# A change to a kernel

A Trainium2 kernel in raw Bass. Each change is traced through the code before it is run; then its result is given, and at the end why.

## The inputs

The reference program's inputs, by name, type and shape:

~~~text
L0_attn_x: float32 [8, 256, 128]
L0_attn_wq_sem: float32 [128, 64]
L0_attn_wk_sem: float32 [128, 64]
L0_attn_wq_geo: float32 [128, 64]
L0_attn_wk_geo: float32 [128, 64]
L0_attn_wv: float32 [128, 128]
L0_attn_wo: float32 [128, 128]
L0_attn_k_sem_null: float32 [64]
L0_attn_k_geo_null: float32 [64]
L0_attn_v_null: float32 [128]
L0_ffn_attn_norm_w: float32 [128]
L0_ffn_ffn_norm_w: float32 [128]
L0_ffn_qkv_w: float32 [128, 1536]
L0_ffn_qkv_b: float32 [1536]
L0_ffn_proj_w: float32 [1024, 128]
L0_ffn_proj_b: float32 [128]
L0_ffn_attn_sink: float32 [16]
L0_ffn_gate_w: float32 [128, 32]
L0_ffn_gate_b: float32 [32]
L0_ffn_W_up: float32 [32, 128, 256]
L0_ffn_W_down: float32 [32, 128, 128]
~~~

## The kernel

This version passes the check below. Parts that the changes do not touch are left out, as marked.

~~~python
import math
from contextlib import ExitStack
import numpy as np
import concourse.bass as bass
from concourse import mybir
ACT = mybir.ActivationFunctionType
ALU = mybir.AluOpType
AX = mybir.AxisListType
F32 = mybir.dt.float32
F32R = mybir.dt.float32r
BF16 = mybir.dt.bfloat16
U32 = mybir.dt.uint32
I32 = mybir.dt.int32
BATCH, T, D = 8, 256, 128
P = 128
TILES = BATCH * T // P
TOKENS = BATCH * T
H = 16
G = 4
KV, DH = 4, 64
QB = H * DH // P
# ... lines 22 to 24 left out
E, TOPK, DFF = 32, 4, 128
# ... lines 26 to 28 left out
ROUNDS = BATCH // 2
UNITS = 2 * 2 * 4
REGION = TOKENS + 4 * P
GROUP = 4
NGROUPS = 24
NBLOCKS = GROUP * NGROUPS
# ... lines 35 to 46 stand in the diff
W_PROJ = W_V + KV * DH
W_GATE = W_PROJ + QB * D
# ... lines 49 to 58 left out
T_ID = 8 * T
T_HEAD = T_ID + P
T_IOTA = T_HEAD + H
T_CID = T_IOTA + E
T_PART = T_CID + NBLOCKS
T_BASE = T_PART + 1
T_IOTA16 = T_BASE + E
T_ONE = T_IOTA16 + TILES
T_END = T_ONE + P
B_ID, B_M0, B_M1 = 0, P, P + 512
B_BEFORE = P + 1024
B_UPTO = B_BEFORE + P
B_ONE = B_UPTO + P
B_BASE = B_ONE + P
B_END = B_BASE + E
def shape_constants():
# ... lines 75 to 83 left out
    ffn = rotary(angle, DH ** -0.5, -sign) + rotary(angle, 1.0, -sign)
# ... lines 85 to 91 left out
    iota = np.tile(np.arange(E, dtype=f32), (P, 1))
    blocks = np.tile(np.arange(NBLOCKS, dtype=f32), (P, 1))
    part = np.arange(P, dtype=f32)[:, None]
# ... lines 95 to 101 left out
    before = (query < key).astype(f32)
# ... lines 103 to 110 left out
    def at(self, name, value):
        return self.sems[name], value + self.past[name]
ATTENTION_SIGNALS = dict(
# ... lines 114 to 116 left out
    v_ready=(2, 2), null_ready=(0, 2), scores_full=(8, 8), rowmax=(8, 8), shift_ready=(8, 8), exp_done=(8, 8),
    pT_full=(8, 8), pT_ready=(8, 8), pT1_ready=(4, 4), yraw_ready=(8, 2), y_full=(0, 2), sink_shift=(2, 2),
# ... lines 119 to 128 stand in the diff
FRAME_US, SCORES_US = 5.2, 1.2
HOLD_US = dict(turn_x=(0.6, 1.0), rope=(1.6, 3.0), value=(0.6, 2.5), null=(0.4, 0.8), weigh=(1.0, 1.0), result=(0.3, 16.5),
               turn_p0=(0.65, 1.5), turn_p1=(0.65, 4.0), turn_r=(0.4, 2.5), project=(2.0, 1.0), turn_h=(0.4, 2.0),
# ... lines 132 to 143 stand in the diff
    def unit(self, lag):
        for k, s in self.now:
# ... lines 146 to 148 left out
class Layer:
    def __init__(self, ffn, signals):
        self.ffn, self.signals = ffn, signals
# ... lines 152 to 159 left out
        at = [-1, 0, 1, 2, 3, 4, 5, 6] if ffn else [4, 5, 5, 6, 6, 7, 7]
        self.slots = UNITS + (17 if ffn else 7)
        steps = [[] for _ in range(self.slots)]
        for lt in range(4):
# ... lines 164 to 175 left out
        self.now, self.until, self.last = 0.0, [0.0] * SIDE, [None] * SIDE
# ... lines 177 to 210 left out
    def step(self, frame, k, step, n):
# ... lines 212 to 220 left out
        owner, self.last[bank] = self.last[bank], freed
        return bank, owner
    def freed_by(self, k, b, kind, arg):
# ... lines 224 to 235 left out
        if kind == "project":
            return "x1_ready", 4 * k + arg + 1
        if kind == "turn_h":
            return "h2T_ready", 4 * k + arg + 1
        if kind == "gate":
# ... lines 241 to 250 stand in the diff
        def sb(name, shape, dt=F32):
            return ctx.enter_context(nc.sbuf_tensor(name, shape, dt))
        def sem(name):
            return ctx.enter_context(nc.semaphore(name))
        ps = ctx.enter_context(nc.psum_tensor("ps", [P, 8, 512], F32))
        BANK_SIDE = 4
        BANK_UP, BANK_XT, BANK_HT, BANK_Y = 0, 4, 5, 6
        xr = sb("xr", [P, TILES * D])
        tb = sb("tb", [P, T_END])
        mk = sb("mk", [P, B_END], BF16)
# ... lines 261 to 264 left out
        ident = tb[:, T_ID:T_ID + P]
        head_mask = tb[:, T_HEAD:T_HEAD + H]
        iota = tb[:, T_IOTA:T_IOTA + E]
# ... lines 268 to 270 left out
        nothing = sb("nothing", [P, BLANK])
# ... lines 272 to 306 left out
        x1 = sb("x1", [P, D])
        junk = sb("junk", [P, D])
# ... lines 309 to 322 stand in the diff
        wtop = sb("wtop", [P, TILES, TOPK])
        picks = sb("picks", [P, TOPK, E])
        rsum = sb("rsum", [P, 1])
        minus_one = sb("minus_one", [P, 1])
        pairs = sb("pairs", [P, 2, E])
# ... lines 328 to 339 stand in the diff
        short_by = sb("short_by", [E, 2])
        step_of = sb("step_of", [E, 2])
        nb = sb("nb", [E, P], BF16)
        chosen = sb("chosen", [E, 2, NBLOCKS])
        region_row = sb("region_row", [P, NBLOCKS])
        block_rows = sb("block_rows", [P, NBLOCKS], I32)
        block_w = sb("block_w", [P, NBLOCKS], I32)
        vz = shared[:, 2 * H * T:2 * H * T + 4 * H * 32].rearrange("p (s c h w) -> p s c h w", s=2, c=2, h=H)
        weights = shared
# ... lines 349 to 355 stand in the diff
        ey = yraw[:, :, :].rearrange("p a b -> p (a b)").rearrange("p (s g d) -> p s g d", s=YSLOTS, g=GROUP)
        loaded_first = sem("loaded_first")
        loaded_second = sem("loaded_second")
        loaded_third = sem("loaded_third")
# ... lines 360 to 366 stand in the diff
        stored = sem("stored")
# ... lines 368 to 375 stand in the diff
                                                 for s in ffn_sems}))]
        moe = [Signals(expert_sems, {s: 0 for s in expert_sems}), Signals(expert_sems, EXPERT_SIGNALS)]
# ... lines 378 to 392 left out
        def take(L, steps, front_step, tail_step):
            for k, (ahead, kind, arg), use in steps:
                misc = side_of(L, use)
# ... lines 396 to 414 left out
        def norms_at(L, f, slot, before):
            if not L.ffn:
                yield from ahead_at(L.plan[f], before)
            elif (f - slot) % 8 == 0 and 1 < (f - slot) // 8 + 1 < BATCH:
# ... lines 419 to 429 stand in the diff
            return 2 * (i - 1) if i else QB
# ... lines 431 to 444 left out
        block = ctx.enter_context(nc.Block())
        @block.sync
        def _(sp):
# ... lines 448 to 474 left out
            sp.wait_ge(permuted, 128)
            load(wm[:, M_O:M_END], by_half, loaded_third)
            load(null_v[:, :], null_by_half, loaded_third)
            def attention(L):
# ... lines 479 to 485 stand in the diff
                            .then_inc(pads_zero, 16)
                S = L.signals
                def swap_pairs(b, i):
                    sp.wait_ge(*S.at("sine_ready", L.ropes * b + i + 1))
                    if later(b):
                        sp.wait_ge(*S.at(f"summed{third(i)}", 16 * b))
# ... lines 492 to 497 stand in the diff
                    sp.wait_ge(*S.at("rT_ready", tile + 1))
                    if later(k) or lt > 1:
                        sp.wait_ge(*S.at(f"r_loaded{par}", (32 if L.ffn else 16) * turn))
                    if L.ffn:
                        sp.dma_start(turned[par], rT[:, par, 0:P]).then_inc(S[f"rT_stored{par}"], 16)
# ... lines 503 to 529 left out
                def body():
                    for f, frame in enumerate(L.plan):
# ... lines 532 to 536 left out
                        for kk, lt in at_slot(frame, [4 * lt + 5 + (lt < 3 or not L.ffn) for lt in range(4)]):
                            store_rows(kk, lt)
                            if not L.ffn:
# ... lines 540 to 545 stand in the diff
                body()
            def experts(number):
                S = moe[number]
                L = layers[2 * number]
                for n in range(4):
# ... lines 551 to 574 stand in the diff
                sp.dma_start(out[b].rearrange("(t p) d -> p t d", p=P),
                             xr[:, b * T:(b + 1) * T].rearrange("p (t d) -> p t d", d=D)).then_inc(stored, 16)
            sp.wait_ge(stored, 16 * BATCH)
        @block.tensor
        def _(pe):
            pe.wait_ge(loaded_first, 16 * LOADS[0])
            pe.wait_ge(prep, 11)
            def attention(L):
# ... lines 583 to 611 left out
                def tail_step(k, misc, use, kind, arg):
# ... lines 613 to 620 left out
                    elif kind == "project":
                        pe.wait_ge(*S.at("yT_ready", tile + 1))
                        blocks = QB if L.ffn else 1
                        for n in range(blocks):
                            w = wf[:, W_PROJ + n * D:W_PROJ + (n + 1) * D] if L.ffn else wm[:, M_O:M_O + D]
                            last = pe.matmul(misc[:, 0:D], yT[:, n * P:(n + 1) * P], w,
# ... lines 627 to 633 stand in the diff
                    elif kind == "place":
                        pe.wait_ge(*S.at("pick_ready", tile + 1))
                        pe.matmul(misc[:, 0:E], mk[:, B_BEFORE:B_BEFORE + P], picked[:, :], start=True, stop=False)
# ... lines 637 to 639 left out
                def ffn_scores(k, s, half):
# ... lines 641 to 654 left out
                    for n in range(2):
                        for side in range(2):
                            rows = slice(DH * side, DH * side + DH)
# ... lines 658 to 746 left out
            def experts(number):
                S = moe[number]
# ... lines 749 to 778 stand in the diff
                    if g >= 2:
                        pe.wait_ge(*S.at("h_ready", g - 1))
                    for b in range(GROUP):
# ... lines 782 to 823 left out
        def _(dve):
            for sems in (ffn_sems, mid_sems):
                for name in PRIMED:
# ... lines 827 to 832 stand in the diff
            for a in range(2):
                dve.tensor_scalar(neg_sink[:, 8 * a:8 * a + 8].rearrange("p (b s n) -> p b s n", b=2, s=2),
                                  sinks[:, a, :, :, :], -1.0, None, ALU.mult).then_inc(prep, 1)
            for side in range(2):
                for n in range(2):
                    rows = slice(DH * side, DH * side + DH)
# ... lines 839 to 847 left out
            def attention(L):
# ... lines 849 to 935 left out
                    dve.tensor_copy(pT[:, s % 2, 0, :], ps[:, BANK_SIDE + L.turned[k, s][0][0], :]).then_inc(S["pT_ready"], 1)
# ... lines 937 to 951 left out
                def tail_step(k, misc, use, kind, arg):
# ... lines 953 to 961 left out
                        dve.wait_ge(*S.at("x1_ready", tile + 1))
                        dve.scalar_tensor_tensor(xt, x1[:, :], 0.5, xt, ALU.mult, ALU.add)
                    elif kind == "project":
                        dve.tensor_tensor(xt, misc[:, 0:D], xt, ALU.add).then_inc(S["x1_ready"], 1)
                    elif kind == "gate":
                        G0 = 5 * tile
                        dve.wait_ge(*S.at("place_step", 3 * tile))
# ... lines 969 to 973 left out
                        dve.tensor_scalar(ntop[:, :], top8[:, 0:1], -1.0, None, ALU.mult).then_inc(S["top_shift"], 1)
                        dve.max_index(out=idx[:, :], in_max=top8[:, :], in_values=gl[:, :])\
                            .then_inc(S["gate_step"], 1)
                        dve.wait_ge(*S.at("gate_step", G0 + 3))
                        dve.tensor_copy(idxf[:, :], idx[:, 0:TOPK]).then_inc(S["gate_step"], 1)
                        dve.wait_ge(*S.at("gate_step", G0 + 4))
                        shape = [P, TOPK, E]
                        dve.tensor_tensor(picks[:, :, :], iota.unsqueeze(1).broadcast_to(shape),
                                          idxf[:, :].unsqueeze(2).broadcast_to(shape), ALU.is_equal)\
                            .then_inc(S["gate_step"], 1)
# ... lines 984 to 1001 stand in the diff
                                dve.wait_ge(*S.at("combined", 8 * b + 2 * n + t - 1))
                            xt = xr[:, b * T + t * P:b * T + t * P + P]
                            w = wtop[:, 2 * b + t:2 * b + t + 1, n:n + 1].rearrange("p t k -> p (t k)")
                            dve.scalar_tensor_tensor(xt, answer[:, par, t, n, :], w, xt, ALU.mult, ALU.add)\
                                .then_inc(S["combined"], 1)
                    dve.wait_ge(*S.at("combined", 8 * b + 8))
                    dve.sem_inc(S["settled"], 1)
# ... lines 1009 to 1054 left out
            def experts(number):
                S = moe[number]
                count = ps[0:E, BANK_XT, 0:2 * NBLOCKS].rearrange("e (n c) -> e n c", n=2)
# ... lines 1058 to 1063 stand in the diff
                                  tb[0:E, T_IOTA16:T_IOTA16 + TILES].unsqueeze(1).broadcast_to([E, 2, TILES]), ALU.is_gt)\
                    .then_inc(S["nb_step"], 1)
                dve.wait_ge(*S.at("nb_step", 1))
                dve.tensor_reduce(nb_two[:, :], nb_more[:, :, :], AX.X, ALU.add).then_inc(S["nb_step"], 1)
                dve.wait_ge(*S.at("nb_step", 2))
                dve.tensor_copy(nb[:, :], nb_two[:, 0:1].broadcast_to([E, P])).then_inc(S["nb_step"], 1)
                dve.scalar_tensor_tensor(short_by[:, :], nb_two[:, :], float(-P),
                                         count[:, :, 0:1].rearrange("e n c -> e (n c)"), ALU.mult, ALU.add)\
                    .then_inc(S["nb_step"], 1)
# ... lines 1073 to 1079 left out
                dve.tensor_tensor(chosen[:, 0, :], block[0:E, :], end, ALU.is_ge).then_inc(S["end_step"], 1)
                dve.wait_ge(*S.at("end_step", 1))
                dve.wait_ge(*S.at("nb_step", 6))
                dve.tensor_scalar(chosen[:, 1, :], chosen[:, 0, :], step_of[:, 1:2], None, ALU.mult)\
                    .then_inc(S["end_step"], 1)
                dve.wait_ge(*S.at("end_step", 2))
                dve.tensor_scalar(chosen[0:1, 1, :], chosen[0:1, 1, :], short_by[0:1, 0:1], float(P), ALU.add, ALU.add)\
                    .then_inc(S["end_step"], 1)
                dve.wait_ge(*S.at("plan_full", 1))
                dve.scalar_tensor_tensor(region_row[:, :], block, float(P), plan[:, 1, :], ALU.mult, ALU.add)\
                    .then_inc(S["plan_step"], 1)
                dve.tensor_scalar(block_w[:, :], plan[:, 0, :], float(E - 1), float(EW), ALU.min, ALU.mult)\
                    .then_inc(S["plan_step"], 1)
# ... lines 1093 to 1104 stand in the diff
                        dve.wait_ge(*S.at("h_full", g - 1))
                    up = ps[:, BANK_UP + 2 * (g % 2):BANK_UP + 2 * (g % 2) + 2, :]\
# ... lines 1107 to 1109 left out
                def copy_h(g):
                    dve.wait_ge(*S.at("h_full", g + 1))
                    if g >= 2:
# ... lines 1113 to 1153 stand in the diff
                                if n:
                                    dve.wait_ge(tail_step, 8 * b + 2 * n + t - 1)
# ... lines 1156 to 1161 left out
        def _(act):
# ... lines 1163 to 1219 left out
                        act.wait_ge(*S.at("x1_ready", tile + 1))
# ... lines 1221 to 1227 left out
                        act.wait_ge(*S.at("top_shift", tile + 1))
# ... lines 1229 to 1252 left out
            def experts(number):
# ... lines 1254 to 1260 left out
                def silu(g):
# ... lines 1262 to 1264 left out
                    up = ps[:, BANK_UP + 2 * (g % 2):BANK_UP + 2 * (g % 2) + 2, :]\
                        .rearrange("p a (b f) -> p (a b) f", b=2)
                    act.activation(sg[:, g % 2, :, :], up[:, :, DFF:2 * DFF], ACT.Silu).then_inc(S["sg_ready"], 1)
# ... lines 1268 to 1274 stand in the diff
                copy_x(1)
                silu(0)
                for g in range(NGROUPS + 1):
# ... lines 1278 to 1281 left out
                    if g >= 1:
                        copy_y(g - 1)
# ... lines 1284 to 1290 stand in the diff
                S = L.signals
                def front_step(b, par, misc, use, kind, i):
                    if kind == "rope" and not L.ffn:
                        pool.wait_ge(*S.at("rot_ready", 2 * (L.ropes * b + i) + 2))
                        if later(b):
                            pool.wait_ge(*S.at("scores_full", 8 * (b - 1)))
# ... lines 1297 to 1316 left out
                def spread_keys(b, par, g):
                    pool.wait_ge(*S.at("kT_ready", b + 1))
                    shape = [P, 4, T]
# ... lines 1320 to 1333 left out
                def rms_norm(k, lt):
                    tile = 4 * k + lt
                    pool.wait_ge(*S.at("square_ready", tile + 1))
                    pool.tensor_tensor(msq_eps[:, :], msq[:, :], eps[:, :], ALU.add).then_inc(S["rms_step"], 1)
                    pool.wait_ge(*S.at("rms_step", 2 * tile + 1))
                    pool.tensor_tensor(rms[:, :], msq_eps[:, :], minus_half[:, 0:1], ALU.pow)\
                        .then_inc(S["rms_step"], 1)
# ... lines 1341 to 1351 stand in the diff
                    pool.wait_ge(*S.at("gate_step", 5 * tile + 5))
                    pool.tensor_tensor(pairs[:, :, :], picks[:, 0:2, :], picks[:, 2:4, :], ALU.add)\
                        .then_inc(S["pick_step"], 1)
                    pool.wait_ge(*S.at("pick_step", step + 2))
                    if later(k) or lt > 0:
# ... lines 1357 to 1377 stand in the diff
                        row_out[:, lt, :], None).then_inc(S[f"sent{lt}"], 16)
                def normalise(k, lt):
# ... lines 1380 to 1384 left out
                    pool.wait_ge(*S.at("yraw_ready", UNITS * k + 4 * lt + 4 if L.ffn else tile + 1))
                    pool.wait_ge(*S.at("x1_ready", tile))
                    if not L.ffn:
                        pool.tensor_tensor(nully[:, :], spread[:, par, P:2 * P], null_v[:, 0:1].broadcast_to([P, P]), ALU.mult)\
                            .then_inc(S["null_step"], 1)
                        pool.wait_ge(*S.at("null_step", 2 * tile + 1))
# ... lines 1391 to 1406 stand in the diff
                if L.ffn:
# ... lines 1408 to 1411 left out
                else:
# ... lines 1413 to 1419 stand in the diff
                            normalise(kk, lt)
# ... lines 1421 to 1430 left out
                        if L.ffn:
# ... lines 1432 to 1441 left out
                            for kk, lt in at_slot(frame, [UNITS + 13]):
                                if kk == ROUNDS - 1:
                                    for n in range(TOPK):
                                        send(kk, 2, n)
                        if not L.ffn:
# ... lines 1447 to 1485 stand in the diff
    from concourse.bass_utils import run_bass_kernel_spmd
# ... lines 1487 to 1504 left out
    rows = np.concatenate([bias[nqk:], a["ffn_proj_b"], a["ffn_attn_sink"], a["ffn_gate_b"], a["attn_v_null"]])[None, :]
# ... lines 1506 to 1518 left out
~~~

## The check

Each version is built for the chip and then run in the instruction-level simulator with its race detector on. The run must end, and the outputs must be finite and agree with the reference within bounds. A version can fail by a data race, a semaphore race, a deadlock, NaN or inf, wrong values, a read of memory that it has not written, or a refusal by the build. The simulator fills memory that was never written with NaN and refuses most reads of bytes that still belong to an earlier tile. The race detector takes semaphore waits and drains, with what follows from them, as order. Queue order serves between TensorE's matmuls and transposes, except in the row-tile case below; on another engine it does not order a compute instruction's write after an earlier compute instruction's read, whatever the distance. It also counts as data races, when nothing orders them, two engines on one PSUM bank and 32-partition quadrant, reads included; two matmuls from different row tiles of one tiling mode into one bank and quadrant; and two Pool instructions in which different Q7 cores both read or both write the same 16 partitions, the cores being counted from each operand's start partition. A wait on an engine's compute instruction covers its earlier compute instructions. Most reads of SBUF or PSUM bytes last written under another tensor's name are refused, padding included.

## Change 1, to the kernel above

~~~diff
--- before.py
+++ after.py
@@ -35,12 +35,12 @@
 assert TOKENS * TOPK // P + E - 1 <= NBLOCKS
 XROWS = E * REGION + 2 * P
 NO_ROWS = E * REGION + P
-STRIPE = P * D
+RW = D + 8
+STRIPE = P * RW
 BLANK = 8 * D
 EW = 2 * DFF + D
 XSLOTS = 7
 YSLOTS = 4
-BY_POOL = 2
 RING = 4
 W_QK, W_V = 0, (QB + KB) * P
 W_SKIP = (QB + KB) * P
@@ -119,10 +119,10 @@
     sink_exp=(2, 2), denom=(2, 2), rinv_ready=(2, 2), null_step=(0, 4), rT_ready=(2, 2), rT_stored0=(16, 16), rT_stored1=(16, 16),
     r_loaded0=(32, 16), r_loaded1=(32, 16), yT_ready=(2, 2), vz_zero=(0, 1),
     base_ready=(1, 0), x1_ready=(2, 2), square_ready=(2, 0), rms_step=(4, 0), h2_ready=(2, 0), h2T_ready=(2, 0),
-    gate_step=(10, 0), pick_step=(8, 0), pick_ready=(2, 0), picked=(2, 0), place_step=(6, 0),
-    top_shift=(2, 0), top_exp=(2, 0), sent0=(32, 0), sent1=(32, 0), sent2=(32, 0), sent3=(32, 0), placed=(2, 0),
-    gathered0=(0, 64), gathered1=(0, 64), combined=(0, 8), settled=(0, 1), )
-PRIMED = ("exp_done", "pT_ready", "pT1_ready", "yraw_ready", "scores_full", "x1_ready", "place_step", "picked", "placed")
+    gate_step=(10, 0), pick_step=(6, 0), pick_ready=(2, 0), picked=(2, 0), place_step=(6, 0),
+    top_shift=(2, 0), top_exp=(2, 0), sent0=(32, 0), sent1=(32, 0), sent2=(32, 0), sent3=(32, 0), coded=(2, 0),
+    gathered0=(0, 8), gathered1=(0, 8), combined=(0, 8), settled=(0, 1), )
+PRIMED = ("exp_done", "pT_ready", "pT1_ready", "yraw_ready", "scores_full", "x1_ready", "place_step", "picked")
 def primed(name):
     return int(name in PRIMED)
 SIDE = 4
@@ -132,12 +132,11 @@
                gate=(0.3, 0.8), place=(0.3, 0.8))
 SLOT_TURNS = [len(range(n, NGROUPS, XSLOTS)) for n in range(XSLOTS)]
 EXPERT_SIGNALS = dict(
-    w_loaded=16 * E, count_full=1, nb_step=6, end_full=1, end_step=3, plan_full=1, plan_step=5,
-    **{f"x_loaded{n}": 16 * (GROUP - BY_POOL) * SLOT_TURNS[n] for n in range(XSLOTS)},
-    **{f"x_pooled{n}": 16 * BY_POOL * SLOT_TURNS[n] for n in range(XSLOTS)},
+    w_loaded=16 * E, count_full=1, nb_step=6, end_full=1, end_step=3, plan_full=1, plan_step=3, own_ready=1,
+    **{f"x_loaded{n}": 16 * GROUP * SLOT_TURNS[n] for n in range(XSLOTS)},
     x_full=NGROUPS, xT_ready=NGROUPS, up_full=NGROUPS, sg_ready=NGROUPS, h_ready=NGROUPS, h_full=NGROUPS,
     hT_ready=NGROUPS, y_full=NGROUPS, y_ready=NGROUPS,
-    **{f"y_stored{n}": 16 * (NGROUPS // YSLOTS) for n in range(YSLOTS)}, at_step=12, at_ready=4)
+    **{f"y_stored{n}": 16 * NGROUPS // YSLOTS * GROUP for n in range(YSLOTS)}, at_step=3 * NGROUPS, at_ready=NGROUPS)
 class Frame:
     def __init__(self, now, steps, weigh):
         self.now, self.steps, self.weigh = now, steps, weigh
@@ -241,10 +240,10 @@
             return "gate_step", 5 * (4 * k + arg) + 1
         return "place_step", 3 * (4 * k + arg) + 1
 def build(nc, x, table, masks, ffn_w, mid_w, columns, rows, w_up, w_down, out):
-    routed = nc.dram_tensor("routed", (XROWS, D), F32).ap()
+    routed = nc.dram_tensor("routed", (XROWS, RW), F32).ap()
     by_half = nc.dram_tensor("by_half", (P, D), F32).ap()
     null_by_half = nc.dram_tensor("null_by_half", (P, 1), F32).ap()
-    answers = nc.dram_tensor("answers", (NBLOCKS * P, D), F32).ap()
+    answers = nc.dram_tensor("answers", (TOKENS * TOPK + P, D), F32).ap()
     turned = [nc.dram_tensor(f"turned_{n}", (H, P), F32).ap() for n in range(2)]
     turned_both = [nc.dram_tensor(f"turned_both_{n}", (H, VD, 2 * P), F32).ap() for n in range(2)]
     with ExitStack() as ctx:
@@ -309,14 +308,12 @@
         msq = sb("msq", [P, 1])
         msq_eps = sb("msq_eps", [P, 1])
         rms = sb("rms", [P, 1])
-        row_out = sb("row_out", [P, 4, D])
+        row_out = sb("row_out", [P, 4, RW])
         h2T = sb("h2T", [P, P])
         gl = sb("gl", [P, E])
         top8 = sb("top8", [P, 8])
         idx = sb("idx", [P, 8], U32)
         idxf = sb("idxf", [P, TOPK])
-        experts_of = sb("experts_of", [P, TILES, TOPK])
-        place_of = sb("place_of", [P, TILES, TOPK])
         ntop = sb("ntop", [P, 1])
         etop = sb("etop", [P, TOPK])
         esum = sb("esum", [P, 1])
@@ -328,12 +325,12 @@
         picked = sb("picked", [P, E], BF16)
         earlier = sb("earlier", [P, E + 1], BF16)
         ranks = sb("ranks", [P, TOPK, E])
-        place = sb("place", [P, TOPK])
         row_at = sb("row_at", [P, 4, TOPK], U32)
-        first_at = sb("first_at", [P, E])
-        matched = sb("matched", [P, 4 * TOPK, E])
-        moved = sb("moved", [P, 4 * TOPK])
-        answer_at = sb("answer_at", [P, TILES, TOPK], U32)
+        own_row = sb("own_row", [P, NBLOCKS, 1 + TOPK])
+        slot_of = sb("slot_of", [P, 1 + TOPK])
+        matched = sb("matched", [P, GROUP, 1 + TOPK])
+        slot = sb("slot", [P, GROUP])
+        answer_at = sb("answer_at", [P, NGROUPS, GROUP], U32)
         answer = swapped[:, 0:4, :].rearrange("p a b -> p (a b)").rearrange("p (s t k d) -> p s t k d", s=2, t=2, k=TOPK)
         nb_more = sb("nb_more", [E, 2, TILES])
         nb_two = sb("nb_two", [E, 2])
@@ -349,7 +346,7 @@
         by_expert = shared[:, :].rearrange("p (e f) -> p e f", e=E)
         last_answers = shared[:, 0:TILES * TOPK * D].rearrange("p (t k d) -> p t k d", t=TILES, k=TOPK)
         queries = qT[:, :, :, :].rearrange("p a b c -> p (a b c)")
-        rows_in = queries[:, 0:XSLOTS * GROUP * D].rearrange("p (s g d) -> p s g d", s=XSLOTS, g=GROUP)
+        rows_in = queries[:, 0:XSLOTS * GROUP * RW].rearrange("p (s g d) -> p s g d", s=XSLOTS, g=GROUP)
         probs = prob[:, :, :, :].rearrange("p a b c -> p (a b c)")
         eT, sg, eh, ehT = (probs[:, 1024 * n:1024 * (n + 1)].rearrange("p (s g d) -> p s g d", s=2, g=GROUP)
                            for n in range(4))
@@ -360,7 +357,8 @@
         cleared = sem("cleared")
         permuted = sem("permuted")
         pads_zero = sem("pads_zero")
-        tail_gathered = [sem(f"tail_gathered{n}") for n in range(RING, TILES)]
+        slots_named = sem("slots_named")
+        tail_loaded = [sem(f"tail_loaded{n}") for n in range(BATCH)]
         tail_step = sem("tail_step")
         prep = sem("prep")
         phase_done = sem("phase_done")
@@ -368,8 +366,6 @@
         mid_sems = {s: sem(f"mid_{s}") for s, n in ATTENTION_SIGNALS.items() if n[1]}
         ffn_sems = {s: sem(f"ffn_{s}") for s, n in ATTENTION_SIGNALS.items() if n[0]}
         expert_sems = {s: sem(f"expert_{s}") for s in EXPERT_SIGNALS}
-        tail_gathered = [ffn_sems[f"sent{n}"] for n in range(RING)] + tail_gathered
-        at_rest = [2 * BATCH * ATTENTION_SIGNALS[f"sent{n}"][0] for n in range(RING)] + [0] * (TILES - RING)
         layers = [Layer(True, Signals(ffn_sems, {s: primed(s) for s in ffn_sems})),
                   Layer(False, Signals(mid_sems, {s: primed(s) for s in mid_sems})),
                   Layer(True, Signals(ffn_sems, {s: primed(s) + int(BATCH * ATTENTION_SIGNALS[s][0])
@@ -419,11 +415,8 @@
                 yield (f - slot) // 8 + 1, (f - slot) // 8 % 2 ^ 1
         def fetches_at(frame):
             for k, s in frame.now:
-                if k < ROUNDS - 1:
-                    if s < 8:
-                        yield 2 * k + 2, 0, s
-                    elif s < 16:
-                        yield 2 * k + 3, 1, s - 8
+                if k < ROUNDS - 1 and s in (0, 8):
+                    yield 2 * k + 2 + s // 8, s // 8
         def third(i):
             return (i + 1) // 2
         def block_of(i):
@@ -479,7 +472,7 @@
                 if L.ffn:
                     if L is layers[0]:
                         sp.dma_start(routed[NO_ROWS:XROWS, :].rearrange("(p r) d -> p (r d)", p=P),
-                                     nothing[:, 0:D]).then_inc(pads_zero, 16)
+                                     nothing[:, 0:RW]).then_inc(pads_zero, 16)
                         ahead = routed[0:E * REGION, :].rearrange("(e r) d -> e (r d)", e=E)[:, 0:STRIPE]
                         sp.dma_start(ahead.rearrange("e (c n) -> e c n", n=BLANK),
                                      nothing[0:E, :].unsqueeze(1).broadcast_to([E, STRIPE // BLANK, BLANK]))\
@@ -492,6 +485,10 @@
                     for n in range(2):
                         sp.dma_start(swapped[n:P:2, i, :], rot_b[1 - n:P:2, i, :])\
                             .then_inc(S[f"swapped{third(i)}"], 16)
+                def fetch(c, par):
+                    sp.dma_start(answer[:, par, :, :, :].rearrange("p t k d -> p t (k d)"),
+                                 answers[2 * P * TOPK * c:2 * P * TOPK * (c + 1), :]
+                                 .rearrange("(t p k) d -> p t (k d)", t=2, k=TOPK)).then_inc(S[f"gathered{par}"], 16)
                 def store_rows(k, lt):
                     tile, par = 4 * k + lt, lt % 2
                     turn = 2 * k + lt // 2
@@ -540,6 +537,15 @@
                                 spread_rows(kk, lt)
                         if L.ffn and 8 <= f < 8 + E:
                             load_experts((f - 8) // 2 * 2, f % 2)
+                        if not L.ffn:
+                            for c, par in fetches_at(frame):
+                                sp.wait_ge(*S.at("combined", 8 * (c - 1)))
+                                fetch(c, par)
+                if not L.ffn:
+                    for n in range(YSLOTS):
+                        sp.wait_ge(*moe[0].at(f"y_stored{n}", 16 * NGROUPS // YSLOTS * GROUP))
+                    for par in range(2):
+                        fetch(par, par)
                 if L.ffn:
                     for i in range(L.ropes):
                         swap_pairs(0, i)
@@ -551,24 +557,24 @@
                     sp.wait_ge(*L.signals.at(f"sent{n}", BATCH * 32))
                 sp.wait_ge(pads_zero, 32)
                 sp.wait_ge(*S.at("plan_step", 3))
-                def store(g):
-                    sp.wait_ge(*S.at("y_ready", g + 1))
-                    sp.dma_start(answers[P * GROUP * g:P * GROUP * (g + 1), :].rearrange("(b p) d -> p b d", p=P),
-                                 ey[:, g % YSLOTS, :, :]).then_inc(S[f"y_stored{g % YSLOTS}"], 16)
                 for g in range(NGROUPS):
-                    blocks = range(BY_POOL, GROUP)
                     rows = [sp.value_load(block_rows[0:1, GROUP * g + b:GROUP * g + b + 1], min_val=0,
-                                          max_val=XROWS - P) for b in blocks]
+                                          max_val=XROWS - P) for b in range(GROUP)]
                     if g >= XSLOTS:
                         sp.wait_ge(*S.at("x_full", g - XSLOTS + 1))
-                    for b, at in zip(blocks, rows):
+                        sp.wait_ge(*S.at("at_ready", g - XSLOTS + 1))
+                    for b, at in enumerate(rows):
                         sp.dma_start(rows_in[:, g % XSLOTS, b, :], routed[bass.ds(at, P), :])\
                             .then_inc(S[f"x_loaded{g % XSLOTS}"], 16)
-                    if g >= XSLOTS:
-                        store(g - XSLOTS)
-                for g in range(NGROUPS - XSLOTS, NGROUPS):
-                    store(g)
-            sp.wait_ge(cleared, 1)
+                if number:
+                    sp.wait_ge(*S.at("y_full", NGROUPS))
+                    for n in range(YSLOTS):
+                        sp.wait_ge(*S.at(f"y_stored{n}", 16 * NGROUPS // YSLOTS * GROUP))
+                    for c in range(BATCH):
+                        sp.dma_start(last_answers[:, 2 * c:2 * c + 2, :, :].rearrange("p t k d -> p t (k d)"),
+                                     answers[2 * P * TOPK * c:2 * P * TOPK * (c + 1), :]
+                                     .rearrange("(t p k) d -> p t (k d)", t=2, k=TOPK)).then_inc(tail_loaded[c], 16)
+            sp.wait_ge(cleared, 3)
             program(sp, attention, experts)
             for b in range(BATCH):
                 sp.wait_ge(tail_step, 8 * (b + 1))
@@ -627,7 +633,7 @@
                                              start=(n == 0), stop=(n == blocks - 1))
                     elif kind == "turn_h":
                         pe.wait_ge(*S.at("h2_ready", tile + 1))
-                        last = pe.transpose(misc[:, 0:P], row_out[:, lt, :], ident)
+                        last = pe.transpose(misc[:, 0:P], row_out[:, lt, 0:D], ident)
                     elif kind == "gate":
                         pe.wait_ge(*S.at("h2T_ready", tile + 1))
                         last = pe.matmul(misc[:, 0:E], h2T[:, :], wf[:, W_GATE:W_GATE + E], start=True, stop=True)
@@ -749,30 +755,26 @@
                 ones = tb[0:E, T_ONE:T_ONE + P]
                 pe.wait_ge(*layers[2 * number].signals.at("picked", TILES))
                 for n in range(2):
-                    pe.matmul(ps[0:E, BANK_XT, n * NBLOCKS:(n + 1) * NBLOCKS], earlier[:, n:n + E],
-                              mk[:, B_ONE:B_ONE + NBLOCKS], start=True, stop=True)
-                pe.matmul(ps[:, BANK_Y + 1, E:2 * E], mk[:, B_ONE:B_ONE + P], earlier[:, 0:E],
-                          start=True, stop=True).then_inc(S["count_full"], 1)
+                    last = pe.matmul(ps[0:E, BANK_XT, n * NBLOCKS:(n + 1) * NBLOCKS], earlier[:, n:n + E],
+                                     mk[:, B_ONE:B_ONE + NBLOCKS], start=True, stop=True)
+                last.then_inc(S["count_full"], 1)
                 pe.wait_ge(*S.at("nb_step", 3))
                 pe.matmul(ps[0:E, BANK_HT, 0:NBLOCKS], mk[0:E, B_UPTO:B_UPTO + E], nb[:, 0:NBLOCKS],
-                          start=True, stop=True)
-                pe.matmul(ps[:, BANK_Y + 1, 0:E], nb[:, :], mk[0:E, B_UPTO:B_UPTO + E],
                           start=True, stop=True).then_inc(S["end_full"], 1)
                 pe.wait_ge(*S.at("end_step", 3))
                 pe.matmul(ps[:, BANK_Y, 0:2 * NBLOCKS], ones, chosen[:, :, :].rearrange("e a b -> e (a b)"),
                           start=True, stop=True).then_inc(S["plan_full"], 1)
-                pe.wait_ge(*S.at("plan_step", 5))
+                pe.wait_ge(*S.at("plan_step", 3))
                 pe.wait_ge(*S.at("w_loaded", 16 * E))
                 def offset(g, b):
                     c = GROUP * g + b
                     return pe.value_load(block_w[0:1, c:c + 1], min_val=0, max_val=(E - 1) * EW)
                 def turn_rows(g):
-                    pe.wait_ge(*S.at(f"x_loaded{g % XSLOTS}", 16 * (GROUP - BY_POOL) * (g // XSLOTS + 1)))
-                    pe.wait_ge(*S.at(f"x_pooled{g % XSLOTS}", 16 * BY_POOL * (g // XSLOTS + 1)))
+                    pe.wait_ge(*S.at(f"x_loaded{g % XSLOTS}", 16 * GROUP * (g // XSLOTS + 1)))
                     if g >= 1:
                         pe.wait_ge(*S.at("xT_ready", g))
                     for b in range(GROUP):
-                        last = pe.transpose(ps[:, BANK_XT, b * P:(b + 1) * P], rows_in[:, g % XSLOTS, b, :], ident)
+                        last = pe.transpose(ps[:, BANK_XT, b * P:(b + 1) * P], rows_in[:, g % XSLOTS, b, 0:D], ident)
                     last.then_inc(S["x_full"], 1)
                 def ups(g, at, ahead):
                     pe.wait_ge(*S.at("xT_ready", g + 1))
@@ -827,6 +829,8 @@
                     if name in sems:
                         dve.sem_inc(sems[name], 1)
             dve.memset(nothing[:, :], 0.0).then_inc(cleared, 1)
+            dve.memset(row_out[:, :, :].rearrange("p t d -> p (t d)"), 0.0).then_inc(cleared, 1)
+            dve.memset(own_row[:, :, :].rearrange("p c n -> p (c n)"), 0.0).then_inc(cleared, 1)
             dve.memset(earlier[:, :], 0.0).then_inc(prep, 1)
             dve.wait_ge(loaded_first, 16 * LOADS[0])
             sinks = row[:, R_SINK:R_SINK + H].rearrange("p (a s b n) -> p a b s n", a=2, s=2, b=2)
@@ -984,18 +988,20 @@
                     elif kind == "place":
                         G0 = 3 * tile
                         shape = [P, TOPK, E]
-                        dve.wait_ge(*S.at("pick_step", 4 * tile + 4))
+                        dve.wait_ge(*S.at("pick_step", 3 * tile + 3))
                         dve.tensor_tensor(ranks[:, :, :], picks[:, :, :], misc[:, 0:E].unsqueeze(1).broadcast_to(shape),
                                           ALU.mult).then_inc(S["place_step"], 1)
                         dve.wait_ge(*S.at("place_step", G0 + 1))
-                        dve.wait_ge(*S.at("placed", tile))
-                        dve.tensor_reduce(place[:, :], ranks[:, :, :], AX.X, ALU.add).then_inc(S["place_step"], 1)
-                        dve.wait_ge(*S.at("place_step", G0 + 2))
                         if later(k):
                             dve.wait_ge(*S.at(f"sent{lt}", 64 * k))
-                        dve.tensor_scalar(row_at[:, lt, :], place[:, :], float(P), None, ALU.add).then_inc(S["place_step"], 1)
+                        place = row_out[:, lt, D + 1:D + 1 + TOPK]
+                        dve.tensor_reduce(place, ranks[:, :, :], AX.X, ALU.add).then_inc(S["place_step"], 1)
+                        dve.tensor_scalar(row_out[:, lt, D:D + 1], tb[:, T_PART:T_PART + 1], float(TOPK),
+                                          float(TOPK * P * tile + 1), ALU.mult, ALU.add).then_inc(S["coded"], 1)
+                        dve.wait_ge(*S.at("place_step", G0 + 2))
+                        dve.tensor_scalar(row_at[:, lt, :], place, float(P), None, ALU.add).then_inc(S["place_step"], 1)
                 def combine(b, par):
-                    dve.wait_ge(*S.at(f"gathered{par}", 64 * (b - par) + 128))
+                    dve.wait_ge(*S.at(f"gathered{par}", 8 * (b - par) + 16))
                     for n in range(TOPK):
                         for t in range(2):
                             if n:
@@ -1058,6 +1064,11 @@
                 end = ps[0:E, BANK_HT, 0:NBLOCKS]
                 plan = ps[:, BANK_Y, 0:2 * NBLOCKS].rearrange("p (a b) -> p a b", a=2)
                 block = tb[:, T_CID:T_CID + NBLOCKS]
+                if number == 0:
+                    dve.tensor_copy(slot_of[:, 1:1 + TOPK], iota[:, 0:TOPK]).then_inc(slots_named, 1)
+                    dve.tensor_scalar(slot_of[:, 0:1], tb[:, T_PART:T_PART + 1], float(TOKENS * TOPK + 1), None, ALU.add)\
+                        .then_inc(slots_named, 1)
+                    dve.wait_ge(slots_named, 2)
                 dve.wait_ge(*S.at("count_full", 1))
                 dve.memset(earlier[:, :], 0.0)
                 dve.tensor_tensor(nb_more[:, :, :], count[:, :, 0:TILES],
@@ -1093,12 +1104,8 @@
                 dve.wait_ge(*S.at("plan_step", 1))
                 dve.tensor_scalar(block_rows[:, :], region_row[:, :], float(NO_ROWS), None, ALU.min)\
                     .then_inc(S["plan_step"], 1)
-                dve.scalar_tensor_tensor(first_at[:, :], ps[:, BANK_Y + 1, 0:E], float(P),
-                                         tb[:, T_BASE:T_BASE + E], ALU.mult, ALU.subtract)\
-                    .then_inc(S["plan_step"], 1)
-                dve.wait_ge(*S.at("plan_step", 4))
-                dve.tensor_tensor(first_at[:, :], first_at[:, :], ps[:, BANK_Y + 1, E:2 * E], ALU.subtract)\
-                    .then_inc(S["plan_step"], 1)
+                dve.tensor_scalar(own_row[:, :, 1:1 + TOPK], region_row[:, :].unsqueeze(2).broadcast_to([P, NBLOCKS, TOPK]),
+                                  tb[:, T_PART:T_PART + 1], float(-P), ALU.add, ALU.add).then_inc(S["own_ready"], 1)
                 def gated(g):
                     dve.wait_ge(*S.at("sg_ready", g + 1))
                     if g >= 2:
@@ -1113,41 +1120,41 @@
                         dve.wait_ge(*S.at("y_full", g - 1))
                     dve.tensor_copy(ehT[:, g % 2, :, :], ps[:, BANK_HT, :].rearrange("p (b d) -> p b d", b=GROUP))\
                         .then_inc(S["hT_ready"], 1)
-                def find_answers(q, step):
-                    tiles = slice(4 * q, 4 * q + 4)
-                    shape = [P, 4 * TOPK, E]
+                def find_answers(g, step):
+                    told = rows_in[:, g % XSLOTS, :, D:D + 1 + TOPK]
                     if step == 0:
-                        if q:
-                            dve.wait_ge(*S.at("at_step", 3 * q))
-                        mine = experts_of[:, tiles, :].rearrange("p t k -> p (t k)")
-                        dve.tensor_tensor(matched[:, :, :], iota.unsqueeze(1).broadcast_to(shape),
-                                          mine.unsqueeze(2).broadcast_to(shape), ALU.is_equal)\
+                        dve.wait_ge(*S.at(f"x_loaded{g % XSLOTS}", 16 * GROUP * (g // XSLOTS + 1)))
+                        if g == 0:
+                            dve.wait_ge(*S.at("own_ready", 1))
+                        else:
+                            dve.wait_ge(*S.at("at_step", 3 * g))
+                        dve.tensor_tensor(matched[:, :, :], told, own_row[:, GROUP * g:GROUP * (g + 1), :], ALU.is_equal)\
                             .then_inc(S["at_step"], 1)
                     elif step == 1:
-                        dve.wait_ge(*S.at("at_step", 3 * q + 1))
+                        dve.wait_ge(*S.at("at_step", 3 * g + 1))
                         dve.tensor_tensor(matched[:, :, :], matched[:, :, :],
-                                          first_at[:, :].unsqueeze(1).broadcast_to(shape), ALU.mult)\
+                                          slot_of[:, :].unsqueeze(1).broadcast_to([P, GROUP, 1 + TOPK]), ALU.mult)\
                             .then_inc(S["at_step"], 1)
                     elif step == 2:
-                        dve.wait_ge(*S.at("at_step", 3 * q + 2))
-                        if q:
-                            dve.wait_ge(*S.at("at_ready", q))
-                        dve.tensor_reduce(moved[:, :], matched[:, :, :], AX.X, ALU.add).then_inc(S["at_step"], 1)
+                        dve.wait_ge(*S.at("at_step", 3 * g + 2))
+                        if g:
+                            dve.wait_ge(*S.at("at_ready", g))
+                        dve.tensor_reduce(slot[:, :], matched[:, :, :], AX.X, ALU.add).then_inc(S["at_step"], 1)
                     else:
-                        dve.wait_ge(*S.at("at_step", 3 * q + 3))
-                        dve.wait_ge(*layers[2 * number].signals.at("placed", TILES))
-                        dve.tensor_tensor(answer_at[:, tiles, :].rearrange("p t k -> p (t k)"),
-                                          place_of[:, tiles, :].rearrange("p t k -> p (t k)"), moved[:, :], ALU.add)\
+                        dve.wait_ge(*S.at("at_step", 3 * g + 3))
+                        dve.scalar_tensor_tensor(answer_at[:, g, :], slot[:, :], -1.0,
+                                                 told[:, :, 0:1].rearrange("p b o -> p (b o)"), ALU.add, ALU.add)\
                             .then_inc(S["at_ready"], 1)
                 for g in range(NGROUPS):
                     gated(g)
-                    if 4 <= g < 20:
-                        find_answers((g - 4) // 4, (g - 4) % 4)
+                    find_answers(g, 0)
+                    find_answers(g, 1)
                     copy_h(g)
+                    find_answers(g, 2)
+                    find_answers(g, 3)
                 if number:
                     for b in range(BATCH):
-                        for t in range(2):
-                            dve.wait_ge(tail_gathered[2 * b + t], at_rest[2 * b + t] + 16 * TOPK)
+                        dve.wait_ge(tail_loaded[b], 16)
                         for n in range(TOPK):
                             for t in range(2):
                                 tile = 2 * b + t
@@ -1268,7 +1275,7 @@
                 def copy_y(g):
                     act.wait_ge(*S.at("y_full", g + 1))
                     if g >= YSLOTS:
-                        act.wait_ge(*S.at(f"y_stored{g % YSLOTS}", 16 * (g // YSLOTS)))
+                        act.wait_ge(*S.at(f"y_stored{g % YSLOTS}", 16 * GROUP * (g // YSLOTS)))
                     act.activation(ey[:, g % YSLOTS, :, :], ps[:, BANK_Y + g % 2, :].rearrange("p (b d) -> p b d", b=GROUP),
                                    ACT.Copy, scale=0.5).then_inc(S["y_ready"], 1)
                 copy_x(0)
@@ -1284,7 +1291,7 @@
             program(act, attention, experts)
         @block.gpsimd
         def _(pool):
-            pool.wait_ge(cleared, 1)
+            pool.wait_ge(cleared, 3)
             pool.wait_ge(loaded_first, 16 * LOADS[0])
             pool.wait_ge(prep, 11)
             def attention(L):
@@ -1341,11 +1348,11 @@
                     pool.wait_ge(*S.at("rms_step", 2 * tile + 2))
                     if later(k):
                         pool.wait_ge(*S.at(f"sent{lt}", 64 * k))
-                    pool.tensor_tensor(row_out[:, lt, :], x1[:, :], rms[:, 0:1].broadcast_to([P, D]), ALU.mult)\
+                    pool.tensor_tensor(row_out[:, lt, 0:D], x1[:, :], rms[:, 0:1].broadcast_to([P, D]), ALU.mult)\
                         .then_inc(S["h2_ready"], 1)
                 def pick(k, lt):
                     tile = 4 * k + lt
-                    step = 4 * tile
+                    step = 3 * tile
                     pool.wait_ge(*S.at("top_exp", tile + 1))
                     pool.tensor_tensor(rsum[:, :], esum[:, :], minus_one[:, :], ALU.pow)\
                         .then_inc(S["pick_step"], 1)
@@ -1357,21 +1364,18 @@
                         pool.wait_ge(*S.at("picked", tile))
                     pool.tensor_tensor(picked[:, :], pairs[:, 0, :], pairs[:, 1, :], ALU.add)\
                         .then_inc(S["pick_ready"], 1)
-                    pool.tensor_copy(experts_of[:, tile:tile + 1, :].rearrange("p t k -> p (t k)"), idxf[:, :])\
-                        .then_inc(S["pick_step"], 1)
                     pool.tensor_tensor(wtop[:, tile:tile + 1, :].rearrange("p t k -> p (t k)"), etop[:, :],
                                        rsum[:, 0:1].broadcast_to([P, TOPK]), ALU.mult).then_inc(S["pick_step"], 1)
                 def account(k, lt):
                     tile = 4 * k + lt
                     pool.wait_ge(*S.at("place_step", 3 * tile + 3))
                     pool.wait_ge(*S.at("pick_ready", tile + 1))
-                    pool.wait_ge(*S.at("pick_step", 4 * tile + 4))
+                    pool.wait_ge(*S.at("pick_step", 3 * tile + 3))
+                    pool.wait_ge(*S.at("coded", tile + 1))
                     pool.wait_ge(*S.at("h2_ready", tile + 1))
                     if L is layers[0] and tile == 0:
                         pool.wait_ge(pads_zero, 32)
                     pool.tensor_tensor(earlier[:, 0:E], earlier[:, 0:E], picked[:, :], ALU.add).then_inc(S["picked"], 1)
-                    pool.tensor_copy(place_of[:, tile:tile + 1, :].rearrange("p t k -> p (t k)"), place[:, :])\
-                        .then_inc(S["placed"], 1)
                 def send(k, lt, n):
                     pool.indirect_dma_start(
                         routed, bass.IndirectOffsetOnAxis(row_at[:, lt, n:n + 1], 0),
@@ -1391,16 +1395,6 @@
                         pool.tensor_tensor(y, y, nully[:, :], ALU.add).then_inc(S["null_step"], 1)
                         pool.wait_ge(*S.at("null_step", 2 * tile + 2))
                     pool.tensor_tensor(yT[:, 0:n], y, r, ALU.mult).then_inc(S["yT_ready"], 1)
-                def fetch(c, par, part):
-                    for j in part:
-                        t, n = j // TOPK, j % TOPK
-                        pool.indirect_dma_start(answer[:, par, t, n, :], None, answers,
-                                                bass.IndirectOffsetOnAxis(answer_at[:, 2 * c + t, n:n + 1], 0)).then_inc(S[f"gathered{par}"], 16)
-                if not L.ffn:
-                    for n in range(YSLOTS):
-                        pool.wait_ge(*moe[0].at(f"y_stored{n}", 16 * (NGROUPS // YSLOTS)))
-                    pool.wait_ge(*moe[0].at("at_ready", 4))
-                    fetch(0, 0, range(8))
                 root(0)
                 if L.ffn:
                     residual_base(0, 0)
@@ -1413,7 +1407,6 @@
                     first_front(L, front_step)
                     for g in range(G):
                         spread_keys(0, 0, g)
-                        fetch(1, 1, range(2 * g, 2 * g + 2))
                 def body():
                     for f, frame in enumerate(L.plan):
                         for kk, lt in at_slot(frame, [4 * lt + 9 for lt in range(4)]):
@@ -1447,39 +1440,17 @@
                             for g in range(G):
                                 for b, par in ahead_at(frame, 5 + g):
                                     spread_keys(b, par, g)
-                            for c, par, j in fetches_at(frame):
-                                if j == 0:
-                                    pool.wait_ge(*S.at("combined", 8 * (c - 1)))
-                                fetch(c, par, (j,))
                 if L is layers[0]:
                     pool.wait_ge(loaded_second, 16 * LOADS[1])
                 body()
             def experts(number):
                 S = moe[number]
-                L = layers[2 * number]
-                for n in range(4):
-                    pool.wait_ge(*L.signals.at(f"sent{n}", BATCH * 32))
-                pool.wait_ge(pads_zero, 32)
-                pool.wait_ge(*S.at("plan_step", 3))
                 for g in range(NGROUPS):
-                    for b in range(BY_POOL):
-                        c = GROUP * g + b
-                        if g >= XSLOTS and b == 0:
-                            pool.wait_ge(*S.at("x_full", g - XSLOTS + 1))
-                        at = pool.value_load(block_rows[0:1, c:c + 1], min_val=0, max_val=XROWS - P)
-                        pool.dma_start(rows_in[:, g % XSLOTS, b, :], routed[bass.ds(at, P), :])\
-                            .then_inc(S[f"x_pooled{g % XSLOTS}"], 16)
-                if number:
-                    for n in range(YSLOTS):
-                        pool.wait_ge(*S.at(f"y_stored{n}", 16 * (NGROUPS // YSLOTS)))
-                    pool.wait_ge(*S.at("at_ready", 4))
-                    pool.wait_ge(*S.at("y_full", NGROUPS))
-                    for tile in range(TILES):
-                        for n in range(TOPK):
-                            pool.indirect_dma_start(
-                                last_answers[:, tile, n, :], None, answers,
-                                bass.IndirectOffsetOnAxis(answer_at[:, tile, n:n + 1], 0))\
-                                .then_inc(tail_gathered[tile], 16)
+                    pool.wait_ge(*S.at("at_ready", g + 1))
+                    pool.wait_ge(*S.at("y_ready", g + 1))
+                    for b in range(GROUP):
+                        pool.indirect_dma_start(answers, bass.IndirectOffsetOnAxis(answer_at[:, g, b:b + 1], 0),
+                                                ey[:, g % YSLOTS, b, :], None).then_inc(S[f"y_stored{g % YSLOTS}"], 16)
             program(pool, attention, experts)
 def kernel(**inputs):
     import concourse.bacc as bacc
~~~

### Trace

1. Hunks in order.
   - Constants: `RW = D + 8` = 136, `STRIPE = P * RW`; `BY_POOL` goes.
   - Signals: `pick_step` 6, `coded` new, `gathered` 8, `placed` gone. `x_loaded` now covers 4 blocks, `x_pooled` is gone, `y_stored` is 384 per slot, `at_step` 72, `at_ready` 24, `own_ready` 1.
   - DRAM: `routed` rows widen to 136; `answers` becomes 8192 + 128 rows.
   - SBUF: `row_out` widens; `own_row`, `slot_of`, `slot` are new; `experts_of`, `place_of`, `place`, `first_at`, `moved` go; `rows_in` widens.
   - Semaphores: `slots_named` and `tail_loaded` replace `tail_gathered`.
   - SP: linear fetches, all row loads, tail loads, `cleared` 3.
   - PE: two matmuls into `BANK_Y + 1` go.
   - DVE: memsets, place written into `row_out`, new `find_answers`.
   - ACT: `y_stored` count.
   - Pool: gathers and loads go, scatter of `ey` into `answers` is added.

2. Shapes of the pads. STRIPE is 128·136 = 17408 and BLANK is 1024, so `STRIPE // BLANK` = 17 exactly, and the view `(c n)` divides. The NO_ROWS write takes 128 rows of 136 from `nothing[:, 0:RW]`, and `nothing` has 1024 columns. `pads_zero` still reaches 32 from two DMAs.

3. Space. Removed: 256 + 256 + 16 + 128 + 64, and `matched` shrinks by 1968. Added: 128 for `row_out`, 1920 for `own_row`, 128 for `answer_at`, 36 for the slots. The sum falls. `rows_in` takes 7·4·136 = 3808 columns of `queries`; the declaration of `qT` is left out. Semaphores: 12 tail, 7 pooled and 1 `placed` go; 1 + 8 + 1 + 1 come.

4. Are all 136 columns written before a send? `dve.memset(row_out...)` fills them, and Pool waits `cleared` 3. Columns 0..127 come from `h2_ready`, 129..132 from the reduce under `place_step`, 128 under `coded`. `account` waits on `place_step` 3·tile+3, `coded` tile+1 and `h2_ready`. Columns 133..135 stay zero.

5. Rewriting of those columns. For k = 1, `dve.wait_ge(*S.at(f"sent{lt}", 64 * k))` now stands before the reduce and before the code write, so the previous four sends of that lt, 4·16 = 64, have landed. For the second ffn layer the past is added. `coded` counts 2·8 = 16 = TILES; `pick_step` 6·8 = 48 = 3·16, and the waits use 3·tile+3. `pick` now makes three increments: reciprocal, pairs, wtop. These agree.

6. The code arithmetic. The code is 4·part + 512·tile + 1, at most 8189, exact in fp32. `own_row` columns 1..4 hold region_row + part − 128, and `row_at` is place + 128, so a real row matches exactly the one k that sent it there; its four places lie in four different experts' regions. `slot_of` gives k. `answer_at` = k − 1 + code = 512·tile + 4·part + k. The fetch view `(t p k) d` from row 1024·c reads tile 2c + t, partition p, pick k. The two agree.

7. Pad rows: code 0 matches `own_row` column 0, memset to 0. Places are 0 while own values are negative for expert 0 and at least 2432 for the rest. Slot = part + 8193, so `answer_at` = 8192 + part, at most 8319, inside the 8320 rows. Blocks clipped to NO_ROWS keep an unclipped region_row no smaller than NO_ROWS, nonzero.

8. Row loads. Slot 0 takes g = 0, 7, 14, 21. Each load for g ≥ 7 waits `x_full` g−6 and `at_ready` g−6. PE and DVE both wait `16 * GROUP * (g // XSLOTS + 1)`: 64 at g = 0, 128 at g = 7, 256 at g = 21. The next 64 cannot start before both readers have finished, so no wait is met by other increments.

9. DVE chain in `find_answers`. Step 0 waits `at_step` 3g, step 1 3g+1, step 2 3g+2 and `at_ready` g, step 3 3g+3. Each read-after-write and each overwrite of `matched` or `slot` has a semaphore wait. `own_ready` closes `own_row` at g = 0. `slot_of` is closed by `slots_named` 2. Both operands of each op start at partition 0, so the quadrant hang does not arise.

10. Is there a cycle in the expert phase? Pool at g waits `at_ready` g+1 and `y_ready` g+1. `copy_y(g)` for g ≥ 4 waits 64·(g//4), met by Pool's group g−4. SP's load of g waits DVE at g−7. PE needs rows only a little ahead of DVE. All dependencies go backwards. `y_stored` ends at 6·4·16 = 384, as waited.

11. Mid fetches on SP. `gathered` par 0: c = 0 gives 16, c = 2 gives 32; combine waits 8·(b−par)+16, that is 16, 32. c = 2 is issued at s = 0 after `combined` 8, c = 3 at s = 8 after 16. The wait stands at the end of SP's frame, and Pool waited in the same frames before. The combine placement is left out; the printed lines show no dependence on SP's later frame. The first fetch follows waits on all four `y_stored`.

12. Tail. SP waits `y_full` 24 (weights no longer read from `shared`) and all `y_stored`, then loads 8 pieces; DVE waits `tail_loaded[b]` 16 each. Pool's former waits on `sent` and `pads_zero` were for loads now on SP, whose own waits remain. PE's removed `BANK_Y + 1` products have no reader left; `plan_step` 3 covers both reads of the plan in `BANK_Y`.

13. The scatter's dump rows. Within one DMA the indices are distinct, since 8192 + part differs by partition. Across DMAs they repeat: about 80 of 96 blocks are used, so the last groups are all empty, and the four scatters of one group write the same 128 rows with nothing between them. The Trainium skill's DMA page says DMAs on one queue are not ordered in their writes. The values are never read: every fetch stops at row 8191. So values are safe. Whether the detector resolves data-dependent rows is not printed. The passing `send` issues scatters into `routed` with no visible wait between the four picks, so whole-tensor treatment cannot be what it does; either true rows, which would expose the repeat, or no check of such rows remains.

14. Weighing. Counts, addresses and waits close throughout; no deadlock, stale read or wrong value was found. The one open risk is the unordered rewriting of dump rows 8192..8319. The riskiest new access otherwise is the fetch from `answers`, closed by the waits on all `y_stored` at 384. The forecast is a narrow pass, with a data race on the dump rows as the alternative.

Verdict before the run: it passes the check (chance of passing: 56 in 100).

### Result

The version failed with a data race.

~~~text
RaceCondition: Single-core race (core 0)
WRITE(answers) without proper synchronization with prior op WRITE(answers) that updates expert_y_stored0 to 16, but this WRITE only waited on expert_y_stored0 >= 0. Both are SDMA packets (numbered per (queue, engine) ring, over the whole run, in the order their producers registered them): prior is packet #88 on SWDGE queue 0 (qPoolDynamic) engine 0; current is packet #90 on SWDGE queue 0 (qPoolDynamic) engine 0: same ring (engine 0), but no packet from #88 up to (not including) #90 carries DMB or WB, and a bit on the later packet itself orders nothing before it. Remedy: DMB or WB on the earlie [cut]
Prior Instruction I-22125 :  PL DMACopy out=[dt.float32@answers_set:[[128, 8320], [1, 128]]] in=[dt.float32@yraw_set:[[2048, 128], [1, 128]], dt.uint32@answer_at_set:[[96, 128], [1, 1]], R[Pool_last_index_22123]] queue=qPoolDynamic mode=Copy oob_is_err=True cce_op=AluOpType.bypass single_packet=False ant_dge_precooked=False  update:S[expert_y_stored0]+=16
Current Instruction I-22131 :  PL DMACopy out=[dt.float32@answers_set:[[128, 8320], [1, 128]]] in=[dt.float32@yraw_set+256:[[2048, 128], [1, 128]], dt.uint32@answer_at_set+2:[[96, 128], [1, 1]], R[Pool_last_index_22129]] queue=qPoolDynamic mode=Copy oob_is_err=True cce_op=AluOpType.bypass single_packet=False ant_dge_precooked=False  update:S[expert_y_stored0]+=16
~~~

## Trying a fix

Step 13 found this fault. Instructions I-22125 and I-22131 scatter `ey` blocks 0 and 2 of group 0; both carry pad rows, so rows from 8192 up repeat across packets #88 and #90 on one ring, with `expert_y_stored0` at 16 unawaited.

~~~diff
--- before.py
+++ after.py
@@ -244,5 +244,5 @@
     by_half = nc.dram_tensor("by_half", (P, D), F32).ap()
     null_by_half = nc.dram_tensor("null_by_half", (P, 1), F32).ap()
-    answers = nc.dram_tensor("answers", (TOKENS * TOPK + P, D), F32).ap()
+    answers = nc.dram_tensor("answers", (TOKENS * TOPK + YSLOTS * GROUP * P, D), F32).ap()
     turned = [nc.dram_tensor(f"turned_{n}", (H, P), F32).ap() for n in range(2)]
     turned_both = [nc.dram_tensor(f"turned_both_{n}", (H, VD, 2 * P), F32).ap() for n in range(2)]
@@ -328,5 +328,5 @@
         row_at = sb("row_at", [P, 4, TOPK], U32)
         own_row = sb("own_row", [P, NBLOCKS, 1 + TOPK])
-        slot_of = sb("slot_of", [P, 1 + TOPK])
+        slot_of = sb("slot_of", [P, YSLOTS * GROUP, 1 + TOPK])
         matched = sb("matched", [P, GROUP, 1 + TOPK])
         slot = sb("slot", [P, GROUP])
@@ -1066,8 +1066,14 @@
                 block = tb[:, T_CID:T_CID + NBLOCKS]
                 if number == 0:
-                    dve.tensor_copy(slot_of[:, 1:1 + TOPK], iota[:, 0:TOPK]).then_inc(slots_named, 1)
-                    dve.tensor_scalar(slot_of[:, 0:1], tb[:, T_PART:T_PART + 1], float(TOKENS * TOPK + 1), None, ALU.add)\
+                    dve.tensor_copy(slot_of[:, :, 1:1 + TOPK],
+                                    iota[:, 0:TOPK].unsqueeze(1).broadcast_to([P, YSLOTS * GROUP, TOPK]))\
                         .then_inc(slots_named, 1)
+                    spare = slot_of[:, :, 0:1].rearrange("p c o -> p (c o)")
+                    dve.tensor_scalar(spare, block[:, 0:YSLOTS * GROUP], float(P), float(TOKENS * TOPK + 1),
+                                      ALU.mult, ALU.add).then_inc(slots_named, 1)
                     dve.wait_ge(slots_named, 2)
+                    dve.tensor_scalar(spare, spare, tb[:, T_PART:T_PART + 1], None, ALU.add)\
+                        .then_inc(slots_named, 1)
+                    dve.wait_ge(slots_named, 3)
                 dve.wait_ge(*S.at("count_full", 1))
                 dve.memset(earlier[:, :], 0.0)
@@ -1134,5 +1140,5 @@
                         dve.wait_ge(*S.at("at_step", 3 * g + 1))
                         dve.tensor_tensor(matched[:, :, :], matched[:, :, :],
-                                          slot_of[:, :].unsqueeze(1).broadcast_to([P, GROUP, 1 + TOPK]), ALU.mult)\
+                                          slot_of[:, GROUP * (g % YSLOTS):GROUP * (g % YSLOTS + 1), :], ALU.mult)\
                             .then_inc(S["at_step"], 1)
                     elif step == 2:
~~~

Sixteen blocks in a row get separate dump rows, 8192 to 10239. Reuse comes four groups later, after `copy_y` waited `y_stored` and Pool waited `y_ready`, so it is ordered. `slot_of` grows by 300 bytes per partition, under the 476 that the change freed. The risks are the strided output of `spare` and a second fault behind this one, likely in the fetches moved to SP. A pass is somewhat likelier than not. Chance of passing: 68 in 100.

The patched version passed the check.

The pass confirms that the repeated dump rows were the fault and that no second one stood behind it in this run; the patched version was not run on a chip. It cures: within a phase, the reuse of a dump row has `y_stored` before it. No overlap of the scatters is given up; the patch costs 1920 more rows in `answers`, 300 bytes per partition, and one more DVE instruction with its wait before the groups. Step 13 found the repeat in the last groups, not in group 0.

## Why change 1 failed

One ring does not order a write after an earlier write, as the Trainium skill's DMA page and the message agree, so DMAs that may be in flight together need distinct rows or a wait. A dump row made of the partition alone gives neither. `short_by` is count − 128·nb, so an expert's pads fill the low partitions of its first block, and the first blocks of two experts meet in them. Before the change, blocks were stored linearly, each to its own rows.

By the code a chip would lose nothing: every fetch stops at row 8191, so whichever write lands last is never read.

The trace in hindsight. Step 13 reached the fault, then set it aside: "either true rows, which would expose the repeat, or no check of such rows remains". It left the choice open, and step 14 forecast a pass. The passing `send` decides nothing against a row check: its picks go to distinct rows, so it is clean under one. The stated check compares accesses to memory and does not ask whether the bytes are read, so a certain repeat should have weighed as a race.

Step 13 also placed the repeat only in the last groups, resting on "about 80 of 96 blocks", which no printed line gives; the code bounds the used blocks only by 64 and 95. Step 7 had the formula 8192 + part in hand, without a block term, and did not apply it to the leading pads of two experts' first blocks, which meet much earlier.

To carry over. When a change scatters padding to a dump area through several DMAs, check that no two DMAs that may be in flight together share a dump row, or put a wait between them. Here it is enough that the row depends on the block modulo 16 as well as on the partition, since `y_stored` orders the reuse four groups later. That the rows are never read spares the values but not the race check.
